# A change to a kernel

A Trainium2 kernel in Tile for eight cores. Each change is traced through the code before it is run; then its result is given, and at the end why.

## The inputs

From the reference program:

~~~python
kernel_name = 'mk_recurrent_d1_jaxref_r4_85f685'
_drawn_inputs = setup_float32
def setup_float32(seed: int=0):
    np.random.seed(seed)
    _w = jnp.asarray
    def _L0_attn_setup():
        import jax, jax.numpy as jnp
        import numpy as np
        B, S, D, H = (2, 512, 512, 16)
        HD = D // H
        NEG = jnp.float32(-1000000000.0)
        key = jax.random.key(0)
        ks = jax.random.split(key, 6)
        slopes = np.array([2 ** (-8.0 * (i + 1) / H) for i in range(H)], dtype=np.float32)
        return {'hidden_states': jax.random.normal(ks[0], (B, S, D), jnp.float32), 'qkv_w': jax.random.normal(ks[1], (3 * D, D), jnp.float32) * (1.0 / np.sqrt(D)), 'qkv_b': jax.random.normal(ks[2], (3 * D,), jnp.float32) * 0.01, 'out_w': jax.random.normal(ks[3], (D, D), jnp.float32) * (1.0 / np.sqrt(D)), 'out_b': jax.random.normal(ks[4], (D,), jnp.float32) * 0.01, 'alibi_slopes': jnp.asarray(slopes)}
    _L0_attn_in = _L0_attn_setup()
    def _L0_ffn_setup():
        import jax, jax.numpy as jnp
        import numpy as np
        B, S, H, E, K, I = (2, 256, 512, 32, 8, 192)
        key = jax.random.key(0)
        ks = jax.random.split(key, 5)
        scaled = lambda k, shp, fan: jax.random.normal(k, shp, jnp.float32) * fan ** (-0.5)
        return {'hidden_states': jax.random.normal(ks[0], (B, S, H), jnp.float32), 'router_w': scaled(ks[1], (E, H), H), 'w_gate': scaled(ks[2], (E, H, I), H), 'w_up': scaled(ks[3], (E, H, I), H), 'w_down': scaled(ks[4], (E, I, H), I)}
    _L0_ffn_in = _L0_ffn_setup()
    _d = {'L0_attn_hidden_states': _L0_attn_in['hidden_states'], 'L0_attn_qkv_w': _L0_attn_in['qkv_w'], 'L0_attn_qkv_b': _L0_attn_in['qkv_b'], 'L0_attn_out_w': _L0_attn_in['out_w'], 'L0_attn_out_b': _L0_attn_in['out_b'], 'L0_attn_alibi_slopes': _L0_attn_in['alibi_slopes'], 'L0_ffn_router_w': _L0_ffn_in['router_w'], 'L0_ffn_w_gate': _L0_ffn_in['w_gate'], 'L0_ffn_w_up': _L0_ffn_in['w_up'], 'L0_ffn_w_down': _L0_ffn_in['w_down']}
    _x0 = _d['L0_attn_hidden_states']
    _d['L0_attn_hidden_states'] = jax.random.normal(jax.random.fold_in(jax.random.key(0), 1), (2, 1024, 512), dtype=_x0.dtype)
    del _x0
    return _d
def setup_float32(seed=0):
    import zlib
    import numpy as np
    out = dict(_drawn_inputs(seed))
    spreads = {}
    factors = {'L0_attn_qkv_b': 40.9, 'L0_attn_out_b': 44.5}
    for name, (base, spread) in spreads.items():
        noise = np.random.default_rng([zlib.crc32(name.encode()), seed]).standard_normal(out[name].shape)
        drawn = base * np.exp(spread * noise) if base else spread * noise
        out[name] = jnp.asarray(drawn.astype(out[name].dtype))
    for name, factor in factors.items():
        out[name] = (out[name] * factor).astype(out[name].dtype)
    return out
def setup_inputs():
    return {k: jnp.asarray(v).astype(jnp.bfloat16) for k, v in setup_float32(0).items()}
~~~

## The kernel

This version passes the check below. Parts that the changes do not touch are left out, as marked.

~~~python
from contextlib import ExitStack
import ml_dtypes
import numpy as np
import concourse.bass as bass
import concourse.tile as tile
from concourse import mybir
from concourse.kernels.custom_comms.operand import DstId, remote_transfer
from concourse.libnrt import (
    TRN2_NUM_CORES_PER_NODE,
    PhysicalAddress,
    get_dma_mask_from_physical,
    logical_to_physical_core_id,
)
BF = mybir.dt.bfloat16
F32 = mybir.dt.float32
AF = mybir.ActivationFunctionType
ALU = mybir.AluOpType
AX = mybir.AxisListType
GROUPS = [list(range(8))]
EPS = 1e-5
SCALE = float(1.0 / np.sqrt(32.0))
CAP = 56
SHIFT = 40.0
LMIN = 1e7
LMAX = 1e32
def input_shard_spec():
    g = ("core_b", "hbm")
    return {
        "L0_ffn_w_gate": (g, None, None),
        "L0_ffn_w_up": (g, None, None),
        "L0_ffn_w_down": (g, None, None),
        "L0_attn_alibi_slopes": (g,),
    }
def _bf(a):
    return np.ascontiguousarray(a.astype(ml_dtypes.bfloat16))
def gather0(tc, cc, recv, dst, src, store):
    engs = [mybir.EngineType.Pool, mybir.EngineType.SP]
    for arm in tc.SwitchCoreId(engs, n=4 * TRN2_NUM_CORES_PER_NODE):
        base = arm.logical - arm.logical % 8
        phys = [logical_to_physical_core_id(base + r, arm.node_id_4, trn_type="TRN2") for r in range(8)]
        masks = [get_dma_mask_from_physical(p, phys[0]) for p in phys]
        rank = arm.logical % 8
        pa = PhysicalAddress.from_phys(phys[0])
        cc.remote_dma_fused(
            [
                remote_transfer(
                    dst_ids=[DstId(rid=pa.rid, pnc=pa.pnc)],
                    dma_engine_mask=masks[rank],
                    remote_sem=recv.sem,
                    src=src,
                    dst=dst[:, rank, :],
                )
            ]
        )
        if rank == 0:
            cc.wait_inc(recv, sum(bin(m).count("1") for m in masks), acquire=[dst])
            store()
def kernel(tc, ins, outs):
    nc = tc.nc
    x = ins["L0_attn_hidden_states"]
    qkvw = ins["L0_attn_qkv_w"]
    qkvb = ins["L0_attn_qkv_b"]
    outw = ins["L0_attn_out_w"]
    outb = ins["L0_attn_out_b"]
    slopes = ins["L0_attn_alibi_slopes"]
    rtw = ins["L0_ffn_router_w"]
# ... lines 67 to 72 left out
    grp = pid % 4
    ident_t = nc.inline_tensor(_bf(np.eye(128)), name="ident_t")
    tri_t = nc.inline_tensor(_bf(np.triu(np.ones((128, 128)), 1)), name="tri_t")
    with ExitStack() as st:
        st.enter_context(nc.allow_non_contiguous_dma(reason="layouts"))
        const = st.enter_context(tc.tile_pool(name="const", bufs=1))
        work = st.enter_context(tc.tile_pool(name="work", bufs=2))
        ps = st.enter_context(tc.tile_pool(name="ps", bufs=2, space=bass.MemoryType.PSUM))
        midst = ExitStack()
        mid = midst.enter_context(tc.tile_pool(name="mid", bufs=1))
        attst = ExitStack()
        att = attst.enter_context(tc.tile_pool(name="att", bufs=1))
        def T(shape, dt, name):
            return const.tile(shape, dt, name=name)
        def M(shape, dt, name):
            return mid.tile(shape, dt, name=name)
        def A(shape, dt, name):
            return att.tile(shape, dt, name=name)
        def P(name, tag, dt=F32, shape=(128, 512)):
            return ps.tile(list(shape), dt, name=name, tag=tag)
        xr = M([128, 8, 512], BF, "xr")
# ... lines 94 to 98 left out
        ident = T([128, 128], BF, "ident")
        nc.scalar.dma_start(out=ident[:], in_=ident_t[:, :])
        rwr = A([32, 512], BF, "rwr")
        nc.scalar.dma_start(out=rwr[:], in_=rtw[:, :])
        tri = T([128, 128], BF, "tri")
        nc.scalar.dma_start(out=tri[:], in_=tri_t[:, :])
        wraw = A([128, 3, 512], BF, "wraw")
        nc.sync.dma_start(
            out=wraw[:],
            in_=qkvw[:, :].rearrange("(j g r) d -> r g j d", j=3, g=4)[:, bass.ds(grp, 1), :, :].rearrange("r o j d -> r (o j) d"),
        )
# ... lines 110 to 115 left out
        wdA = M([128, 8, 512], BF, "wdA")
        wdB = M([128, 4, 512], BF, "wdB")
        for hf in range(2):
# ... lines 119 to 132 left out
        for j, src in ((0, wgd), (1, wud)):
# ... lines 134 to 138 left out
        owr = M([128, 4, 512], BF, "owr")
        nc.sync.dma_start(out=owr[:], in_=outw[:, :].rearrange("(n p) d -> p n d", p=128))
        obb = T([128, 512], BF, "obb")
        nc.sync.dma_start(out=obb[:], in_=outb[:].rearrange("(o n) -> o n", o=1).to_broadcast([128, 512]))
        xres = T([128, 2, 512], BF, "xres")
# ... lines 144 to 148 left out
        hA = M([128, 8, 8, 64], BF, "hA")
        hB = M([128, 4, 8, 64], BF, "hB")
        V = A([128, 8, 4, 33], BF, "V")
# ... lines 152 to 154 left out
        D = A([128, 4, 1024], BF, "D")
        xnA = xr
        xnT = M([128, 4, 1024], BF, "xnT")
        wT = T([128, 4, 3, 128], BF, "wT")
        rwT = T([128, 4, 32], BF, "rwT")
# ... lines 160 to 163 left out
        L = A([128, 8, 32], F32, "L")
# ... lines 165 to 172 left out
        Wo = T([128, 8, 8], BF, "Wo")
# ... lines 174 to 179 left out
        kT = A([128, 1024], BF, "kT")
        Sel = M([128, 8, 8, 64], BF, "Sel")
        Selw = M([128, 8, 8, 64], BF, "Selw")
        xg = M([128, 4, 8, 8, CAP], BF, "xg")
        owT = T([128, 4, 512], BF, "owT")
        oT = T([128, 8, 130], BF, "oT")
        rl = T([128, 8, 4], F32, "rl")
        SelT = xnT[:].rearrange("p a (b c) -> p a b c", b=8)
        def stats_dve(t):
            stt = work.tile([128, 6], F32, name="stt", bufs=3)
            nc.vector.bn_stats(stt[:], xr[:, t, :])
            return lambda: nc.vector.bn_aggr(mv[:, t, :], stt[:])
        def stats_act(t):
            i = t - 4
            nc.scalar.activation(junk[:], xr[:, t, :], AF.Copy, accum_out=ac[:, i, 0:1])
            nc.scalar.activation(junk[:], xr[:, t, :], AF.Square, accum_out=ac[:, i, 1:2])
        def stats_fix(t0, n):
            s_ = slice(t0, t0 + n)
            i_ = slice(t0 - 4, t0 - 4 + n)
            nc.vector.tensor_scalar(mv[:, s_, 0], ac[:, i_, 0], 1.0 / 512, None, op0=ALU.mult)
            m2 = work.tile([128, 4], F32, name="m2")
            nc.vector.tensor_tensor(m2[:, 0:n], mv[:, s_, 0], mv[:, s_, 0], op=ALU.mult)
            nc.vector.scalar_tensor_tensor(mv[:, s_, 1], ac[:, i_, 1], 1.0 / 512, m2[:, 0:n], op0=ALU.mult, op1=ALU.subtract)
        def rstd(t0, n):
            s_ = slice(t0, t0 + n)
            ve = work.tile([128, 4], F32, name="ve")
            nc.vector.tensor_scalar(ve[:, 0:n], mv[:, s_, 1], EPS, None, op0=ALU.add)
            nc.gpsimd.tensor_tensor(rs[:, s_], ve[:, 0:n], mhalf[:, 0:n], op=ALU.pow)
        def apply(t, eng=nc.vector):
            eng.tensor_scalar(xnA[:, t, :], xr[:, t, :], mv[:, t, 0:1], rs[:, t : t + 1], op0=ALU.subtract, op1=ALU.mult)
        def xpose(t, eng):
            pt = P("ptx", "mo"[t % 2], BF)
            for c in range(4):
                nc.tensor.transpose(pt[:, c * 128 : (c + 1) * 128], xnA[:, t, :].rearrange("p (n c) -> p c n", c=4)[:, c, :], ident[:])
            eng(xnT[:, :, t * 128 : (t + 1) * 128], pt[:].rearrange("p (c n) -> p c n", c=4))
        def wpose(j, eng):
            pt = P("ptw", "s", BF)
            for c in range(4):
                nc.tensor.transpose(pt[:, c * 128 : (c + 1) * 128], wraw[:, j, :].rearrange("p (n c) -> p c n", c=4)[:, c, :], ident[:])
            eng(wT[:, :, j, :], pt[:].rearrange("p (c n) -> p c n", c=4))
        def dtab(h):
            nc.scalar.activation(D[:, h, :], rel[:], AF.Exp, scale=slf[:, h : h + 1])
        def logits(hf):
            s4 = slice(hf * 4, hf * 4 + 4)
            lg = P("lg", "s", F32, (128, 4, 32))
            for tt in range(4):
                t = hf * 4 + tt
                for c in range(4):
                    nc.tensor.matmul(lg[:, tt, :], xnT[:, c, t * 128 : (t + 1) * 128], rwT[:, c, :], start=(c == 0), stop=(c == 3))
            return lambda: nc.vector.tensor_copy(L[:, s4, :], lg[:])
        def top8(hf):
            for t in range(hf * 4, hf * 4 + 4):
                nc.vector.max(t8[:, t, :], L[:, t, :])
        def strike(hf):
            for t in range(hf * 4, hf * 4 + 4):
                nc.vector.match_replace(Lr[:, t, :], t8[:, t, :], L[:, t, :], -3e38)
        def selo_(hf):
            s4 = slice(hf * 4, hf * 4 + 4)
            gs = bass.ds(grp * 8, 8)
            nc.vector.tensor_tensor(selo[:, s4, :], L[:, s4, gs], Lr[:, s4, gs], op=ALU.not_equal)
        def selall(hf):
            s4 = slice(hf * 4, hf * 4 + 4)
            nc.vector.tensor_tensor(sel[:, s4, :], L[:, s4, :], Lr[:, s4, :], op=ALU.not_equal)
            nc.gpsimd.tensor_tensor(Le[:, s4, :], L[:, s4, :], t8[:, s4, 0:1].to_broadcast([128, 4, 32]), op=ALU.subtract)
        def slots(hf):
            s4 = slice(hf * 4, hf * 4 + 4)
            pp = P("pp", "o", F32, (128, 4, 8))
            nc.tensor.matmul(pp[:], tri[:], selo[:, s4, :], start=True, stop=True)
            return lambda: nc.vector.scalar_tensor_tensor(pm[:, s4, :], pp[:], 1.0, selo[:, s4, :], op0=ALU.add, op1=ALU.mult)
        def slotb(hf):
            s4 = slice(hf * 4, hf * 4 + 4)
            nc.vector.tensor_scalar(pmb[:, s4, :], pm[:, s4, :], -1.0, None, op0=ALU.add)
        def wexp(hf):
            s4 = slice(hf * 4, hf * 4 + 4)
            nc.scalar.activation(Le[:, s4, :], Le[:, s4, :], AF.Exp)
            nc.gpsimd.tensor_tensor(Le[:, s4, :], Le[:, s4, :], sel[:, s4, :], op=ALU.mult)
        def wnorm(hf):
            s4 = slice(hf * 4, hf * 4 + 4)
            nc.vector.tensor_reduce(sm[:, s4], Le[:, s4, :], axis=AX.X, op=ALU.add)
            nc.vector.reciprocal(sm[:, s4], sm[:, s4])
            nc.gpsimd.tensor_tensor(
                Wo[:, s4, :], Le[:, s4, bass.ds(grp * 8, 8)], sm[:, s4].unsqueeze(2).to_broadcast([128, 4, 8]), op=ALU.mult
            )
        def mksel(t):
            nc.vector.tensor_tensor(
                Sel[:, t, :, :],
                io64[:].unsqueeze(1).to_broadcast([128, 8, 64]),
                pmb[:, t, :].unsqueeze(2).to_broadcast([128, 8, 64]),
                op=ALU.is_equal,
            )
        def mkselw(t):
            nc.gpsimd.tensor_tensor(Selw[:, t, :, :], Sel[:, t, :, :], Wo[:, t, :].unsqueeze(2).to_broadcast([128, 8, 64]), op=ALU.mult)
        def qk(j, hf, tag):
            cs = slice(hf * 512, hf * 512 + 512)
            pq = P("pq", tag)
            for c in range(4):
                nc.tensor.matmul(pq[:], wT[:, c, j, :], xnT[:, c, cs], start=(c == 0), stop=(c == 3))
            yield
            nc.scalar.activation(
                (qT, kT)[j][:, cs], pq[:], AF.Identity, bias=(qbs[:] if j == 0 else qbf[:, 1:2]), scale=(SCALE if j == 0 else 1.0)
            )
        def vproj(hf, eng, tag):
            pv = P("pv", tag, F32, (128, 4, 128))
            for tt in range(4):
                t = hf * 4 + tt
                for c in range(4):
                    nc.tensor.matmul(pv[:, tt, :], xnT[:, c, t * 128 : (t + 1) * 128], wT[:, c, 2, :], start=(c == 0), stop=(c == 3))
            yield
            eng(V[:, hf * 4 : hf * 4 + 4, :, 0:32], pv[:].rearrange("p t (h d) -> p t h d", h=4))
        def dispatch(t, c2):
            pg = P("pgt", "m", BF, (128, 2, 8, CAP))
            for ci in range(2):
                c = c2 * 2 + ci
                for e in range(8):
                    nc.tensor.transpose(
                        pg[:, ci, e, :], xnA[:, t, :].rearrange("p (n c) -> p c n", c=4)[:, c, :], Sel[:, t, e, 0:CAP]
                    )
            yield
            (nc.scalar.copy if c2 else nc.vector.tensor_copy)(xg[:, 2 * c2 : 2 * c2 + 2, :, t, :], pg[:])
        def selt(tp, tag):
            pt = P("pst", tag, BF, (128, 8, 128))
            for e in range(8):
                for i in range(2):
                    nc.tensor.transpose(pt[64 * i : 64 * i + 64, e, :], Selw[:, 2 * tp + i, e, :], ident[:])
            yield
            (nc.vector.tensor_copy if tp % 2 else nc.scalar.copy)(SelT[:, tp, :, :], pt[:])
        def mkow(n, tag, eng):
            pt = P("pto", tag, BF)
            for c in range(4):
                nc.tensor.transpose(pt[:, c * 128 : (c + 1) * 128], owr[:, n, c * 128 : (c + 1) * 128], ident[:])
            yield
            eng(owT[:, :, n * 128 : (n + 1) * 128], pt[:].rearrange("p (c n) -> p c n", c=4))
        NS = 8 * CAP
        hold = {}
        def gate(src, part, p, name):
            dst = work.tile([128, NS], BF, name=name, bufs=3)
            o = slice(0, 128) if part == "g" else slice(64, 128)
            s_ = slice(0, 128) if part == "g" else slice(0, 64)
            if p:
                th = work.tile([128, NS], BF, name="th")
                nc.scalar.activation(th[o, :], src[s_, :], AF.Tanh, scale=0.5)
                nc.vector.scalar_tensor_tensor(dst[o, :], th[o, :], 1.0, src[s_, :], op0=ALU.add, op1=ALU.mult)
            else:
                nc.scalar.activation(dst[o, :], src[s_, :], AF.Silu)
            return dst
        def gu(e, part, p, tag):
            ep, k = e // 2, e % 2
            pt = P("p" + part, tag, F32, (128, NS))
            for c in range(4):
                xe = xg[:, c, e, :, :].rearrange("p t s -> p (t s)")
                w = {"g": wgu[:, 0, e, c, 0:128], "u": wgu[:, 1, e, c, 0:128], "x": wx[:, e, c, :]}[part]
                nc.tensor.matmul(pt[:], w, xe, start=(c == 0), stop=(c == 3))
            yield
            half = 0.5 if p else 1.0
            if part == "g":
                hold[e] = gate(pt, "g", p, "sg")
            elif part == "u":
                nc.vector.scalar_tensor_tensor(
                    hA[:, e, :, 0:CAP],
                    hold.pop(e)[:].rearrange("p (t s) -> p t s", t=8),
                    half,
                    pt[:].rearrange("p (t s) -> p t s", t=8),
                    op0=ALU.mult,
                    op1=ALU.mult,
                )
            else:
                sx = gate(pt, "x", p, "sx")
                nc.vector.scalar_tensor_tensor(
                    hB[64 * k : 64 * k + 64, ep, :, 0:CAP],
                    sx[64:128, :].rearrange("p (t s) -> p t s", t=8),
                    half,
                    pt[64:128, :].rearrange("p (t s) -> p t s", t=8),
                    op0=ALU.mult,
                    op1=ALU.mult,
                )
        oacs = {}
        pts = {}
        def geom(qh, kb):
            off = max(0, kb * 128 - qh * 512)
            return off, 512 - off
# ... lines 360 to 373 left out
        def expo(s, pss):
            n = geom(s[0], s[1])[1]
            pT = att.tile([128, 2, 512], BF, name="pT", bufs=6)
            pts[s] = pT
            nc.scalar.activation(pT[:, :, 0:n], pss[:, :, 0:n], AF.Exp, bias=shf[:])
        def weigh(qh, kb, hp):
            off, n = geom(qh, kb)
            j0 = qh * 512 + off - kb * 128
            pT = pts[qh, kb, hp]
            nc.vector.tensor_tensor(pT[:, :, 0:n], pT[:, :, 0:n], D[:, hp * 2 : hp * 2 + 2, j0 : j0 + n], op=ALU.mult)
# ... lines 384 to 401 left out
        def onorm(qh):
            oac = oacs.pop(qh)
            for i in range(2):
                qs = slice(qh * 4 + 2 * i, qh * 4 + 2 * i + 2)
                nc.vector.reciprocal(rl[:, qs, :], oac[i][:, :, :, 32])
                on = work.tile([128, 2, 4, 32], BF, name="on", bufs=4)
                ons[qh, i] = on
                nc.vector.tensor_tensor(
                    on[:], oac[i][:, :, :, 0:32], rl[:, qs, :].unsqueeze(3).to_broadcast([128, 2, 4, 32]), op=ALU.mult
                )
        def ounit(qh, i, tag):
            qs = slice(qh * 4 + 2 * i, qh * 4 + 2 * i + 2)
            po = P("pot", tag, BF, (128, 2, 128))
            for k in range(2):
                nc.tensor.transpose(po[:, k, :], ons[qh, i][:, k, :, :].rearrange("p h d -> p (h d)"), ident[:])
            yield
            nc.scalar.activation(oT[:, qs, 0:128], po[:], AF.Identity, bias=qbf[:, 2:3])
        def okmoe():
            nc.vector.tensor_scalar(okt[:, 0:64], pm[:].rearrange("p t e -> p (t e)"), float(CAP), None, op0=ALU.is_le)
            yield
        def okatt():
            rlf = rl[:].rearrange("p q h -> p (q h)")
            nc.vector.tensor_scalar(okt[:, 64:96], rlf, 1.0 / LMAX, None, op0=ALU.is_ge)
            nc.vector.scalar_tensor_tensor(okt[:, 64:96], rlf, 1.0 / LMIN, okt[:, 64:96], op0=ALU.is_le, op1=ALU.mult)
            nc.vector.tensor_reduce(nbad[:], okt[:], axis=AX.X, op=ALU.add)
            nc.vector.tensor_scalar(
                oT[:, :, 128:129], nbad[:].unsqueeze(1).to_broadcast([128, 8, 1]), -1.0, 96.0, op0=ALU.mult, op1=ALU.add
            )
            yield
        def fin_gen(g):
            for _ in g:
                pass
        V_, S_ = nc.vector.tensor_copy, nc.scalar.copy
        ENGS = {mybir.EngineType.PE, mybir.EngineType.Activation, mybir.EngineType.DVE, mybir.EngineType.Pool}
        with tc.manual_schedule(engines=ENGS):
# ... lines 437 to 443 left out
            pt = P("ptr", "s", BF, (128, 128))
            for c in range(4):
                nc.tensor.transpose(pt[:, c * 32 : (c + 1) * 32], rwr[:].rearrange("p (n c) -> p c n", c=4)[:, c, :], ident[0:32, 0:32])
            nc.scalar.copy(rwT[:], pt[:].rearrange("p (c n) -> p c n", c=4))
# ... lines 448 to 473 left out
            xpose(2, S_)
            xpose(3, V_)
            wpose(0, S_)
            wpose(1, V_)
# ... lines 478 to 483 left out
            wpose(2, S_)
            xpose(4, S_)
            xpose(5, V_)
            xpose(6, S_)
# ... lines 488 to 526 left out
        NE_T = 5
        steps = [(qh, kb, hp) for qh in range(2) for kb in range(4 * (qh + 1)) for hp in range(2)]
        ds = [[dispatch(t, c2) for c2 in range(2)] for t in range(8)]
        fills = ds[0:3] + [[qk(0, 1, "m"), qk(1, 1, "m")], [vproj(1, V_, "m")]] + ds[3:8]
        fills += [[gu(e, p, True, "m")] for e in range(NE_T) for p in "gux"]
        NF = len(fills) - 3 * NE_T
        LAG = 2
        with tc.manual_schedule(engines=ENGS):
# ... lines 535 to 583 left out
        ypool = midst.enter_context(tc.tile_pool(name="ypool", bufs=1))
        y = ypool.tile([128, 8, 4, 512], BF, name="y")
        def down(ep, th):
            pds = [P("pd", "s", F32, (128, 2, 512)) for _ in range(2)]
            for i in range(2):
                tp = 2 * th + i
                for k in range(2):
                    e = 2 * ep + k
                    nc.tensor.matmul(
                        pds[i][:, k, :], hA[:, e, 2 * tp : 2 * tp + 2, :].rearrange("p t s -> p (t s)"), wdA[:, e, :], start=True, stop=False
                    )
            for i in range(2):
                tp = 2 * th + i
                for k in range(2):
                    ks = slice(64 * k, 64 * k + 64)
                    nc.tensor.matmul(
                        pds[i][:, k, :], hB[ks, ep, 2 * tp : 2 * tp + 2, :].rearrange("p t s -> p (t s)"), wdB[ks, ep, :], start=False, stop=True
                    )
            yield
            nc.vector.tensor_copy(y[:, 2 * ep : 2 * ep + 2, 2 * th, :], pds[0][:])
            nc.scalar.copy(y[:, 2 * ep : 2 * ep + 2, 2 * th + 1, :], pds[1][:])
        with tc.manual_schedule(engines=ENGS):
            G = lambda e, p, t: gu(e, p, False, t)
            units = [
                G(5, "g", "m"), down(0, 0), G(5, "u", "m"), ounit(1, 0, "o"), ounit(1, 1, "o"), down(0, 1), okmoe(), okatt(), G(5, "x", "m"),
                mkow(0, "o", V_), mkow(1, "o", S_), down(1, 0), G(6, "g", "m"), mkow(2, "o", V_), mkow(3, "o", S_), down(1, 1),
                G(6, "u", "m"), G(6, "x", "o"), down(2, 0), G(7, "g", "m"), selt(0, "o"), down(2, 1), G(7, "u", "m"), selt(1, "o"),
                G(7, "x", "m"), selt(2, "o"), selt(3, "m"), down(3, 0), down(3, 1),
# ... lines 612 to 620 left out
        with tc.collective(replica_groups=GROUPS, shared_outs=[oR[:]], sems=1) as cc:
            (rs_,) = cc.sems
            inc = cc.remote_dma_broadcast_einops(oR[:], oT[:], remote_sem=rs_, rearrange="R p S f -> S p R f")
            cc.wait_inc(rs_, inc, acquire=[oR[:]])
        partv = xr[:].rearrange("p t d -> p (t d)").rearrange("p (h s f) -> p h s f", h=2, s=8)
        pR = T([128, 2, 8, 256], BF, "pR")
        al = xg[:].rearrange("p c e t s -> p (c e t s)")[:, 0:8192].rearrange("p (h b r f) -> p h b r f", h=2, b=2, r=8)
        fin = T([128, 2, 2, 256], BF, "fin")
        sS = T([128, 2, 512], BF, "sS")
        def combine(hf, tp, eng):
            cs = slice(hf * 256, hf * 256 + 256)
            pc = P("pc", "s", F32, (128, 2, 512))
            for e in range(8):
                for i in range(2):
                    ks = slice(64 * i, 64 * i + 64)
                    nc.tensor.matmul(pc[:, i, 0:256], SelT[ks, tp, e, :], y[ks, e, tp, cs], start=(e == 0), stop=(e == 7))
            eng(partv[:, hf, 2 * tp : 2 * tp + 2, :], pc[:, :, 0:256])
        def swap(cc, hf):
            inc = cc.remote_dma_broadcast_einops(
                pR[:, hf, :, :], partv[:, hf, :, :], remote_sem=cc.sems[hf], rearrange="R p S f -> S p R f"
            )
            cc.wait_inc(cc.sems[hf], inc, acquire=[pR[:, hf, :, :]])
        def outproj(b):
            po = P("po", "o")
            for g in range(4):
                nc.tensor.matmul(po[:], oR[:, b * 4 + g, 0:128], owT[:, g, :], start=(g == 0), stop=(g == 3))
            nc.vector.tensor_tensor(sS[:, b, :], po[:], obb[:], op=ALU.add)
        def final(hf, src, b):
            cs = slice(hf * 256, hf * 256 + 256)
            a = work.tile([128, 256], BF, name="a")
            nc.scalar.activation(a[:], src, AF.Silu)
            a2 = work.tile([128, 256], BF, name="a2")
            nc.vector.tensor_tensor(a2[:], a[:], sS[:, b, cs], op=ALU.mult)
            nc.vector.tensor_tensor(fin[:, hf, b, :], a2[:], xres[:, b, cs], op=ALU.add)
        def store(hf, b):
            cs = slice(hf * 256, hf * 256 + 256)
            nc.sync.dma_start(out=out[b, :, cs].rearrange("(t p) d -> p t d", p=128), in_=al[:, hf, b])
        MAN = ENGS - {mybir.EngineType.Pool}
        with tc.collective(replica_groups=GROUPS, shared_outs=[pR[:], al], sems=6) as cc:
            def gather(hf, b):
                gather0(tc, cc, cc.sems[2 + 2 * hf + b], al[:, hf, b], fin[:, hf, b], lambda: store(hf, b))
# ... lines 662 to 665 left out
            prv = pR[:, 0, :, :].rearrange("p (b u v) f -> p b u v f", b=2, u=2)
            f2s = []
            with tc.manual_schedule(engines=MAN):
                outproj(0)
                outproj(1)
                combine(1, 0, V_)
                combine(1, 1, S_)
                combine(1, 2, V_)
                combine(1, 3, S_)
            swap(cc, 1)
            with tc.manual_schedule(engines=MAN):
                for b in range(2):
                    f1 = work.tile([128, 2, 256], F32, name="f1")
                    f2 = work.tile([128, 256], F32, name="f2")
                    nc.vector.tensor_tensor(f1[:], prv[:, b, 0], prv[:, b, 1], op=ALU.add)
                    nc.vector.tensor_tensor(f2[:], f1[:, 0], f1[:, 1], op=ALU.add)
                    f2s.append(f2)
                    final(0, f2[:], b)
            gather(0, 0)
            gather(0, 1)
            with tc.manual_schedule(engines=MAN):
                for b in range(2):
                    pf = P("pf", "m", F32, (128, 256))
                    for g in range(4):
                        nc.tensor.matmul(pf[:], ident[:], pR[:, 1, b * 4 + g, :], start=(g == 0), stop=(g == 3))
                    final(1, pf[:], b)
# ... lines 692 to 696 left out
            gather(1, 0)
            gather(1, 1)
        flag = nc.values_load(flagt[0:1, 0:1], min_val=0, max_val=2**20)
        with tc.If(flag > 0):
            pRf = pR[:].rearrange("p h s f -> p (h s f)").rearrange("p (s f) -> p s f", s=8)
            alf = al.rearrange("p h b r f -> p (h b r f)").rearrange("p (r f) -> p r f", r=8)
            finf = fin[:].rearrange("p h b f -> p (h b f)").rearrange("p (b f) -> p b f", b=2)
            fbst = ExitStack()
            fb = fbst.enter_context(tc.tile_pool(name="fb", bufs=1))
# ... lines 706 to 708 left out
            for t in range(8):
                fst = fb.tile([128, 6], F32, name="fst", bufs=2)
                fmv = fb.tile([128, 2], F32, name="fmv", bufs=2)
                frs = fb.tile([128, 1], F32, name="frs", bufs=2)
# ... lines 713 to 717 left out
                pt = P("fpx", "o", BF)
                for c in range(4):
                    nc.tensor.transpose(pt[:, c * 128 : (c + 1) * 128], xnA[:, t, :].rearrange("p (n c) -> p c n", c=4)[:, c, :], ident[:])
                nc.scalar.copy(fxT[:, :, t * 128 : (t + 1) * 128], pt[:].rearrange("p (c n) -> p c n", c=4))
            fsel = Sel[:].rearrange("p t e s -> p (t e s)")
            fselw = Selw[:].rearrange("p t e s -> p (t e s)")
# ... lines 724 to 728 left out
            for hf in range(2):
                cs = slice(hf * 512, hf * 512 + 512)
                for j, dst in ((0, fq), (1, fk)):
                    pq = P("fpq", "m")
                    for c in range(4):
                        nc.tensor.matmul(pq[:], wT[:, c, j, :], fxT[:, c, cs], start=(c == 0), stop=(c == 3))
                    nc.vector.tensor_scalar(dst[:, cs], pq[:], qbf[:, j : j + 1], (SCALE if j == 0 else 1.0), op0=ALU.add, op1=ALU.mult)
                pv = P("fpv", "m", F32, (128, 4, 128))
                for tt in range(4):
                    t = hf * 4 + tt
                    for c in range(4):
                        nc.tensor.matmul(pv[:, tt, :], fxT[:, c, t * 128 : (t + 1) * 128], wT[:, c, 2, :], start=(c == 0), stop=(c == 3))
                nc.scalar.copy(fV[:, hf * 4 : hf * 4 + 4, :], pv[:])
            frel = fb.tile([128, 1024], F32, name="frel")
            nc.gpsimd.iota(frel[:], pattern=[[1, 1024]], base=-896, channel_multiplier=-1, allow_small_or_imprecise_dtypes=True)
            for qb in range(8):
                w = (qb + 1) * 128
                fo = fb.tile([128, 4, 32], BF, name="fo", bufs=2)
                for h in range(4):
# ... lines 748 to 757 left out
                    sc = fb.tile([128, 1024], F32, name="sc")
# ... lines 759 to 764 left out
                    nm = fb.tile([128, 1], F32, name="nm", bufs=2)
                    nc.vector.tensor_reduce(nm[:], sc[:, 0:w], axis=AX.X, op=ALU.max)
                    nc.vector.tensor_scalar(nm[:], nm[:], -1.0, None, op0=ALU.mult)
                    fl = fb.tile([128, 1], F32, name="fl", bufs=2)
# ... lines 769 to 783 left out
            wof = fb.tile([128, 8, 8], F32, name="wof")
            nc.vector.tensor_copy(wof[:], Wo[:])
            fpart = y[:, 0:2, :, :].rearrange("p e t n -> p (e t) n")
            for hf in range(2):
# ... lines 788 to 805 left out
                for tt in range(4):
                    t = hf * 4 + tt
                    ts_ = slice(tt * 128, tt * 128 + 128)
                    acc = fb.tile([128, 1024], F32, name="sc")[:, 0:512]
# ... lines 810 to 820 left out
            with tc.collective(replica_groups=GROUPS, shared_outs=[oR[:], pRf, alf], sems=3) as cc:
                i0 = cc.remote_dma_broadcast_einops(oR[:], oT[:], remote_sem=cc.sems[0], rearrange="R p S f -> S p R f")
                i1 = cc.remote_dma_broadcast_einops(pRf, fpart, remote_sem=cc.sems[1], rearrange="R p S f -> S p R f")
                cc.wait_inc(cc.sems[0], i0, acquire=[oR[:]])
                cc.wait_inc(cc.sems[1], i1, acquire=[pRf])
                for b in range(2):
                    outproj(b)
# ... lines 828 to 830 left out
                    fa = fb.tile([128, 512], BF, name="fa")
# ... lines 832 to 834 left out
                i2 = cc.remote_dma_broadcast_einops(alf, finf.rearrange("p b n -> p (b n)"), remote_sem=cc.sems[2], repeat="R p f -> S p R f")
                cc.wait_inc(cc.sems[2], i2, acquire=[alf])
            for b in range(2):
                nc.sync.dma_start(out=out[b, :, :].rearrange("(t p) d -> p t d", p=128), in_=alf[:, :, b * 512 : b * 512 + 512])
# ... lines 839 to 841 left out
~~~

## The check

Each version is built for the chip and then run in the instruction-level simulator with its race detector on. The run must end, and the outputs must be finite and agree with the reference within bounds. A version can fail by a data race, a semaphore race, a deadlock, NaN or inf, wrong values, a read of memory that it has not written, or a refusal by the build. The simulator fills memory that was never written with NaN and refuses most reads of bytes that still belong to an earlier tile. Tile gives a tile its slot at its first write; tiles of one tag take their slots in the order in which the code first writes them, while other ready work may be reordered; a deadlock over slots is found when the kernel is built. The race detector takes semaphore waits and drains, with what follows from them, as order. Queue order serves between TensorE's matmuls and transposes, except in the row-tile case below; on another engine it does not order a compute instruction's write after an earlier compute instruction's read, whatever the distance. It also counts as data races, when nothing orders them, two engines on one PSUM bank and 32-partition quadrant, reads included; two matmuls from different row tiles of one tiling mode into one bank and quadrant; and two Pool instructions in which different Q7 cores both read or both write the same 16 partitions, the cores being counted from each operand's start partition. A wait on an engine's compute instruction covers its earlier compute instructions. Most reads of SBUF or PSUM bytes last written under another tensor's name are refused, padding included.

## Change 1, to the kernel above

~~~diff
--- before.py
+++ after.py
@@ -23,6 +23,7 @@
 SHIFT = 40.0
 LMIN = 1e7
 LMAX = 1e32
+PIECES = [(0, 256), (256, 256)]
 def input_shard_spec():
     g = ("core_b", "hbm")
     return {
@@ -98,15 +99,13 @@
         nc.scalar.dma_start(out=slb[:], in_=slopes[:].rearrange("(o n) -> o n", o=1).to_broadcast([128, 4]))
         ident = T([128, 128], BF, "ident")
         nc.scalar.dma_start(out=ident[:], in_=ident_t[:, :])
-        rwr = A([32, 512], BF, "rwr")
-        nc.scalar.dma_start(out=rwr[:], in_=rtw[:, :])
+        rwT = T([128, 4, 32], BF, "rwT")
+        nc.scalar.dma_start_transpose(out=rwT[:], in_=rtw[:, :])
+        wT = T([128, 3, 4, 128], BF, "wT")
+        for j in range(3):
+            nc.scalar.dma_start_transpose(out=wT[:, j, :, :], in_=qkvw[bass.ds(grp * 128 + j * 512, 128), :])
         tri = T([128, 128], BF, "tri")
         nc.scalar.dma_start(out=tri[:], in_=tri_t[:, :])
-        wraw = A([128, 3, 512], BF, "wraw")
-        nc.sync.dma_start(
-            out=wraw[:],
-            in_=qkvw[:, :].rearrange("(j g r) d -> r g j d", j=3, g=4)[:, bass.ds(grp, 1), :, :].rearrange("r o j d -> r (o j) d"),
-        )
         qkb = T([128, 3], BF, "qkb")
         nc.sync.dma_start(
             out=qkb[:],
@@ -136,8 +135,8 @@
                     out=wx[:, :, c, 64 * j : 64 * j + 64],
                     in_=src[:, :, 128:192].rearrange("e (p c) i -> c p e i", c=4)[c],
                 )
-        owr = M([128, 4, 512], BF, "owr")
-        nc.sync.dma_start(out=owr[:], in_=outw[:, :].rearrange("(n p) d -> p n d", p=128))
+        owT = T([128, 4, 512], BF, "owT")
+        nc.sync.dma_start_transpose(out=owT[:], in_=outw[:, :])
         obb = T([128, 512], BF, "obb")
         nc.sync.dma_start(out=obb[:], in_=outb[:].rearrange("(o n) -> o n", o=1).to_broadcast([128, 512]))
         xres = T([128, 2, 512], BF, "xres")
@@ -155,8 +154,6 @@
         D = A([128, 4, 1024], BF, "D")
         xnA = xr
         xnT = M([128, 4, 1024], BF, "xnT")
-        wT = T([128, 4, 3, 128], BF, "wT")
-        rwT = T([128, 4, 32], BF, "rwT")
         mv = A([128, 8, 2], F32, "mv")
         ac = A([128, 4, 2], F32, "ac")
         rs = A([128, 8], F32, "rs")
@@ -179,9 +176,8 @@
         qT = A([128, 1024], BF, "qT")
         kT = A([128, 1024], BF, "kT")
         Sel = M([128, 8, 8, 64], BF, "Sel")
-        Selw = M([128, 8, 8, 64], BF, "Selw")
+        Selw = M([128, 4, 8, 2, 64], BF, "Selw")
         xg = M([128, 4, 8, 8, CAP], BF, "xg")
-        owT = T([128, 4, 512], BF, "owT")
         oT = T([128, 8, 130], BF, "oT")
         rl = T([128, 8, 4], F32, "rl")
         SelT = xnT[:].rearrange("p a (b c) -> p a b c", b=8)
@@ -210,13 +206,8 @@
         def xpose(t, eng):
             pt = P("ptx", "mo"[t % 2], BF)
             for c in range(4):
-                nc.tensor.transpose(pt[:, c * 128 : (c + 1) * 128], xnA[:, t, :].rearrange("p (n c) -> p c n", c=4)[:, c, :], ident[:])
+                nc.tensor.transpose(pt[:, c * 128 : (c + 1) * 128], xnA[:, t, c * 128 : (c + 1) * 128], ident[:])
             eng(xnT[:, :, t * 128 : (t + 1) * 128], pt[:].rearrange("p (c n) -> p c n", c=4))
-        def wpose(j, eng):
-            pt = P("ptw", "s", BF)
-            for c in range(4):
-                nc.tensor.transpose(pt[:, c * 128 : (c + 1) * 128], wraw[:, j, :].rearrange("p (n c) -> p c n", c=4)[:, c, :], ident[:])
-            eng(wT[:, :, j, :], pt[:].rearrange("p (c n) -> p c n", c=4))
         def dtab(h):
             nc.scalar.activation(D[:, h, :], rel[:], AF.Exp, scale=slf[:, h : h + 1])
         def logits(hf):
@@ -268,12 +259,12 @@
                 op=ALU.is_equal,
             )
         def mkselw(t):
-            nc.gpsimd.tensor_tensor(Selw[:, t, :, :], Sel[:, t, :, :], Wo[:, t, :].unsqueeze(2).to_broadcast([128, 8, 64]), op=ALU.mult)
+            nc.gpsimd.tensor_tensor(Selw[:, t // 2, :, t % 2, :], Sel[:, t, :, :], Wo[:, t, :].unsqueeze(2).to_broadcast([128, 8, 64]), op=ALU.mult)
         def qk(j, hf, tag):
             cs = slice(hf * 512, hf * 512 + 512)
             pq = P("pq", tag)
             for c in range(4):
-                nc.tensor.matmul(pq[:], wT[:, c, j, :], xnT[:, c, cs], start=(c == 0), stop=(c == 3))
+                nc.tensor.matmul(pq[:], wT[:, j, c, :], xnT[:, c, cs], start=(c == 0), stop=(c == 3))
             yield
             nc.scalar.activation(
                 (qT, kT)[j][:, cs], pq[:], AF.Identity, bias=(qbs[:] if j == 0 else qbf[:, 1:2]), scale=(SCALE if j == 0 else 1.0)
@@ -283,7 +274,7 @@
             for tt in range(4):
                 t = hf * 4 + tt
                 for c in range(4):
-                    nc.tensor.matmul(pv[:, tt, :], xnT[:, c, t * 128 : (t + 1) * 128], wT[:, c, 2, :], start=(c == 0), stop=(c == 3))
+                    nc.tensor.matmul(pv[:, tt, :], xnT[:, c, t * 128 : (t + 1) * 128], wT[:, 2, c, :], start=(c == 0), stop=(c == 3))
             yield
             eng(V[:, hf * 4 : hf * 4 + 4, :, 0:32], pv[:].rearrange("p t (h d) -> p t h d", h=4))
         def dispatch(t, c2):
@@ -296,19 +287,8 @@
                     )
             yield
             (nc.scalar.copy if c2 else nc.vector.tensor_copy)(xg[:, 2 * c2 : 2 * c2 + 2, :, t, :], pg[:])
-        def selt(tp, tag):
-            pt = P("pst", tag, BF, (128, 8, 128))
-            for e in range(8):
-                for i in range(2):
-                    nc.tensor.transpose(pt[64 * i : 64 * i + 64, e, :], Selw[:, 2 * tp + i, e, :], ident[:])
-            yield
-            (nc.vector.tensor_copy if tp % 2 else nc.scalar.copy)(SelT[:, tp, :, :], pt[:])
-        def mkow(n, tag, eng):
-            pt = P("pto", tag, BF)
-            for c in range(4):
-                nc.tensor.transpose(pt[:, c * 128 : (c + 1) * 128], owr[:, n, c * 128 : (c + 1) * 128], ident[:])
-            yield
-            eng(owT[:, :, n * 128 : (n + 1) * 128], pt[:].rearrange("p (c n) -> p c n", c=4))
+        def selt(tp):
+            nc.sync.dma_start_transpose(out=SelT[:, tp, :, :], in_=Selw[:, tp, :, :, :].rearrange("p e i s -> p (e i s)"))
         NS = 8 * CAP
         hold = {}
         def gate(src, part, p, name):
@@ -441,10 +421,6 @@
             nc.gpsimd.iota(rel[:], pattern=[[-1, 1024]], base=0, channel_multiplier=1, allow_small_or_imprecise_dtypes=True)
             nc.vector.tensor_copy(slf[:], slb[:])
             nc.vector.tensor_scalar(rel[:, 0:128], rel[:, 0:128], 0.0, None, op0=ALU.min)
-            pt = P("ptr", "s", BF, (128, 128))
-            for c in range(4):
-                nc.tensor.transpose(pt[:, c * 32 : (c + 1) * 32], rwr[:].rearrange("p (n c) -> p c n", c=4)[:, c, :], ident[0:32, 0:32])
-            nc.scalar.copy(rwT[:], pt[:].rearrange("p (c n) -> p c n", c=4))
             dtab(0)
             dtab(1)
             a0 = stats_dve(0)
@@ -473,15 +449,12 @@
             rstd(4, 4)
             xpose(2, S_)
             xpose(3, V_)
-            wpose(0, S_)
-            wpose(1, V_)
             l0 = logits(0)
             apply(4)
             apply(5)
             apply(7, nc.gpsimd)
             apply(6)
             l0()
-            wpose(2, S_)
             xpose(4, S_)
             xpose(5, V_)
             xpose(6, S_)
@@ -581,34 +554,43 @@
             onorm(1)
             carry = pend[0] if pend else None
         attst.close()
+        for tp in range(4):
+            selt(tp)
         ypool = midst.enter_context(tc.tile_pool(name="ypool", bufs=1))
         y = ypool.tile([128, 8, 4, 512], BF, name="y")
-        def down(ep, th):
-            pds = [P("pd", "s", F32, (128, 2, 512)) for _ in range(2)]
+        def down(ep, th, wide=True):
+            if wide:
+                pds = [P("pd", "s", F32, (128, 2, 512)) for _ in range(2)]
+                o = [[pds[i][:, k, :] for k in range(2)] for i in range(2)]
+            else:
+                pds = [[P("pd1", "mo"[i]) for k in range(2)] for i in range(2)]
+                o = [[pds[i][k][:] for k in range(2)] for i in range(2)]
             for i in range(2):
                 tp = 2 * th + i
                 for k in range(2):
                     e = 2 * ep + k
-                    nc.tensor.matmul(
-                        pds[i][:, k, :], hA[:, e, 2 * tp : 2 * tp + 2, :].rearrange("p t s -> p (t s)"), wdA[:, e, :], start=True, stop=False
-                    )
+                    nc.tensor.matmul(o[i][k], hA[:, e, 2 * tp : 2 * tp + 2, :].rearrange("p t s -> p (t s)"), wdA[:, e, :], start=True, stop=False)
             for i in range(2):
                 tp = 2 * th + i
                 for k in range(2):
                     ks = slice(64 * k, 64 * k + 64)
                     nc.tensor.matmul(
-                        pds[i][:, k, :], hB[ks, ep, 2 * tp : 2 * tp + 2, :].rearrange("p t s -> p (t s)"), wdB[ks, ep, :], start=False, stop=True
+                        o[i][k], hB[ks, ep, 2 * tp : 2 * tp + 2, :].rearrange("p t s -> p (t s)"), wdB[ks, ep, :], start=False, stop=True
                     )
             yield
-            nc.vector.tensor_copy(y[:, 2 * ep : 2 * ep + 2, 2 * th, :], pds[0][:])
-            nc.scalar.copy(y[:, 2 * ep : 2 * ep + 2, 2 * th + 1, :], pds[1][:])
+            if wide:
+                nc.vector.tensor_copy(y[:, 2 * ep : 2 * ep + 2, 2 * th, :], pds[0][:])
+                nc.scalar.copy(y[:, 2 * ep : 2 * ep + 2, 2 * th + 1, :], pds[1][:])
+            else:
+                for i in range(2):
+                    nc.vector.tensor_copy(y[:, 2 * ep, 2 * th + i, :], o[i][0])
+                    nc.scalar.copy(y[:, 2 * ep + 1, 2 * th + i, :], o[i][1])
         with tc.manual_schedule(engines=ENGS):
             G = lambda e, p, t: gu(e, p, False, t)
             units = [
-                G(5, "g", "m"), down(0, 0), G(5, "u", "m"), ounit(1, 0, "o"), ounit(1, 1, "o"), down(0, 1), okmoe(), okatt(), G(5, "x", "m"),
-                mkow(0, "o", V_), mkow(1, "o", S_), down(1, 0), G(6, "g", "m"), mkow(2, "o", V_), mkow(3, "o", S_), down(1, 1),
-                G(6, "u", "m"), G(6, "x", "o"), down(2, 0), G(7, "g", "m"), selt(0, "o"), down(2, 1), G(7, "u", "m"), selt(1, "o"),
-                G(7, "x", "m"), selt(2, "o"), selt(3, "m"), down(3, 0), down(3, 1),
+                G(5, "g", "m"), down(0, 0), G(5, "u", "m"), ounit(1, 0, "o"), ounit(1, 1, "o"), down(0, 1), okmoe(), okatt(),
+                G(5, "x", "m"), down(1, 0), G(6, "g", "o"), down(1, 1), G(6, "u", "o"), G(6, "x", "m"), down(2, 0),
+                G(7, "g", "m"), G(7, "u", "m"), G(7, "x", "o"), down(2, 1), down(3, 0, False), down(3, 1),
             ]
             pend = carry
             for u in units:
@@ -622,85 +604,82 @@
             (rs_,) = cc.sems
             inc = cc.remote_dma_broadcast_einops(oR[:], oT[:], remote_sem=rs_, rearrange="R p S f -> S p R f")
             cc.wait_inc(rs_, inc, acquire=[oR[:]])
-        partv = xr[:].rearrange("p t d -> p (t d)").rearrange("p (h s f) -> p h s f", h=2, s=8)
-        pR = T([128, 2, 8, 256], BF, "pR")
-        al = xg[:].rearrange("p c e t s -> p (c e t s)")[:, 0:8192].rearrange("p (h b r f) -> p h b r f", h=2, b=2, r=8)
-        fin = T([128, 2, 2, 256], BF, "fin")
+        partf = xr[:].rearrange("p t d -> p (t d)")
+        pR = T([128, 4096], BF, "pR")
+        al = xg[:].rearrange("p c e t s -> p (c e t s)")[:, 0:8192]
+        fin = T([128, 1024], BF, "fin")
         sS = T([128, 2, 512], BF, "sS")
-        def combine(hf, tp, eng):
-            cs = slice(hf * 256, hf * 256 + 256)
+        def piece(buf, k, n):
+            c0, w = PIECES[k]
+            return buf[:, n * c0 : n * (c0 + w)].rearrange("p (n f) -> p n f", n=n)
+        def combine(k, tp, eng):
+            c0, w = PIECES[k]
             pc = P("pc", "s", F32, (128, 2, 512))
             for e in range(8):
                 for i in range(2):
                     ks = slice(64 * i, 64 * i + 64)
-                    nc.tensor.matmul(pc[:, i, 0:256], SelT[ks, tp, e, :], y[ks, e, tp, cs], start=(e == 0), stop=(e == 7))
-            eng(partv[:, hf, 2 * tp : 2 * tp + 2, :], pc[:, :, 0:256])
-        def swap(cc, hf):
-            inc = cc.remote_dma_broadcast_einops(
-                pR[:, hf, :, :], partv[:, hf, :, :], remote_sem=cc.sems[hf], rearrange="R p S f -> S p R f"
-            )
-            cc.wait_inc(cc.sems[hf], inc, acquire=[pR[:, hf, :, :]])
+                    nc.tensor.matmul(pc[:, i, 0:w], SelT[ks, tp, e, :], y[ks, e, tp, c0 : c0 + w], start=(e == 0), stop=(e == 7))
+            eng(piece(partf, k, 8)[:, 2 * tp : 2 * tp + 2, :], pc[:, :, 0:w])
+        def swap(cc, k):
+            dst = piece(pR, k, 8)
+            inc = cc.remote_dma_broadcast_einops(dst, piece(partf, k, 8), remote_sem=cc.sems[k], rearrange="R p S f -> S p R f")
+            cc.wait_inc(cc.sems[k], inc, acquire=[dst])
         def outproj(b):
             po = P("po", "o")
             for g in range(4):
                 nc.tensor.matmul(po[:], oR[:, b * 4 + g, 0:128], owT[:, g, :], start=(g == 0), stop=(g == 3))
             nc.vector.tensor_tensor(sS[:, b, :], po[:], obb[:], op=ALU.add)
-        def final(hf, src, b):
-            cs = slice(hf * 256, hf * 256 + 256)
-            a = work.tile([128, 256], BF, name="a")
-            nc.scalar.activation(a[:], src, AF.Silu)
-            a2 = work.tile([128, 256], BF, name="a2")
-            nc.vector.tensor_tensor(a2[:], a[:], sS[:, b, cs], op=ALU.mult)
-            nc.vector.tensor_tensor(fin[:, hf, b, :], a2[:], xres[:, b, cs], op=ALU.add)
-        def store(hf, b):
-            cs = slice(hf * 256, hf * 256 + 256)
-            nc.sync.dma_start(out=out[b, :, cs].rearrange("(t p) d -> p t d", p=128), in_=al[:, hf, b])
+        def final(k):
+            c0, w = PIECES[k]
+            cs = slice(c0, c0 + w)
+            pf = P("pf", "m", F32, (128, 2, w))
+            rv = piece(pR, k, 8).rearrange("p (b g) f -> p b g f", b=2)
+            for g in range(4):
+                nc.tensor.matmul(pf[:], ident[:], rv[:, :, g, :], start=(g == 0), stop=(g == 3))
+            a = work.tile([128, 2, 256], BF, name="a")
+            nc.scalar.activation(a[:, :, 0:w], pf[:], AF.Silu)
+            nc.vector.tensor_tensor(a[:, :, 0:w], a[:, :, 0:w], sS[:, :, cs], op=ALU.mult)
+            nc.vector.tensor_tensor(piece(fin, k, 2), a[:, :, 0:w], xres[:, :, cs], op=ALU.add)
+        def store(k):
+            c0, w = PIECES[k]
+            src = piece(al, k, 16).rearrange("p (r b) f -> p r b f", r=8)
+            for b in range(2):
+                nc.sync.dma_start(out=out[b, :, c0 : c0 + w].rearrange("(t p) d -> p t d", p=128), in_=src[:, :, b, :])
         MAN = ENGS - {mybir.EngineType.Pool}
-        with tc.collective(replica_groups=GROUPS, shared_outs=[pR[:], al], sems=6) as cc:
-            def gather(hf, b):
-                gather0(tc, cc, cc.sems[2 + 2 * hf + b], al[:, hf, b], fin[:, hf, b], lambda: store(hf, b))
+        NPC = len(PIECES)
+        with tc.collective(replica_groups=GROUPS, shared_outs=[pR[:], al], sems=2 * NPC) as cc:
+            def gather(k):
+                dst = piece(al, k, 16).rearrange("p (r b) f -> p r (b f)", r=8)
+                gather0(tc, cc, cc.sems[NPC + k], dst, piece(fin, k, 2).rearrange("p b f -> p (b f)"), lambda: store(k))
             with tc.manual_schedule(engines=MAN):
                 for tp in range(4):
                     combine(0, tp, (V_, S_)[tp % 2])
             swap(cc, 0)
-            prv = pR[:, 0, :, :].rearrange("p (b u v) f -> p b u v f", b=2, u=2)
-            f2s = []
             with tc.manual_schedule(engines=MAN):
                 outproj(0)
                 outproj(1)
-                combine(1, 0, V_)
-                combine(1, 1, S_)
-                combine(1, 2, V_)
-                combine(1, 3, S_)
-            swap(cc, 1)
+                for k in range(1, NPC):
+                    for tp in range(4):
+                        combine(k, tp, (V_, S_)[tp % 2])
+                    if k < NPC - 1:
+                        swap(cc, k)
+                    final(k - 1)
+            swap(cc, NPC - 1)
+            gather(0)
             with tc.manual_schedule(engines=MAN):
-                for b in range(2):
-                    f1 = work.tile([128, 2, 256], F32, name="f1")
-                    f2 = work.tile([128, 256], F32, name="f2")
-                    nc.vector.tensor_tensor(f1[:], prv[:, b, 0], prv[:, b, 1], op=ALU.add)
-                    nc.vector.tensor_tensor(f2[:], f1[:, 0], f1[:, 1], op=ALU.add)
-                    f2s.append(f2)
-                    final(0, f2[:], b)
-            gather(0, 0)
-            gather(0, 1)
-            with tc.manual_schedule(engines=MAN):
-                for b in range(2):
-                    pf = P("pf", "m", F32, (128, 256))
-                    for g in range(4):
-                        nc.tensor.matmul(pf[:], ident[:], pR[:, 1, b * 4 + g, :], start=(g == 0), stop=(g == 3))
-                    final(1, pf[:], b)
+                final(NPC - 1)
                 pk = P("pk", "o", F32, (128, 2))
                 nc.vector.tensor_reduce(nbad[:], oR[:, :, 128], axis=AX.X, op=ALU.add)
                 nc.vector.tensor_copy(fsum[:], nbad[:])
                 nc.tensor.matmul(pk[0:1, 0:1], ones[:], fsum[:], start=True, stop=True)
                 nc.vector.tensor_copy(flagt[:], pk[0:1, 0:1])
-            gather(1, 0)
-            gather(1, 1)
+            for k in range(1, NPC):
+                gather(k)
         flag = nc.values_load(flagt[0:1, 0:1], min_val=0, max_val=2**20)
         with tc.If(flag > 0):
-            pRf = pR[:].rearrange("p h s f -> p (h s f)").rearrange("p (s f) -> p s f", s=8)
-            alf = al.rearrange("p h b r f -> p (h b r f)").rearrange("p (r f) -> p r f", r=8)
-            finf = fin[:].rearrange("p h b f -> p (h b f)").rearrange("p (b f) -> p b f", b=2)
+            pRf = pR[:].rearrange("p (s f) -> p s f", s=8)
+            alf = al.rearrange("p (r f) -> p r f", r=8)
+            finf = fin[:].rearrange("p (b f) -> p b f", b=2)
             fbst = ExitStack()
             fb = fbst.enter_context(tc.tile_pool(name="fb", bufs=1))
             fxT = xg[:].rearrange("p c e t s -> p (c e t s)")[:, 8192:12288].rearrange("p (c n) -> p c n", c=4)
@@ -715,12 +694,13 @@
                 nc.vector.tensor_scalar(frs[:], fmv[:, 1:2], EPS, None, op0=ALU.add)
                 nc.gpsimd.tensor_tensor(frs[:], frs[:], mhalf[:, 0:1], op=ALU.pow)
                 nc.vector.tensor_scalar(xr[:, t, :], xr[:, t, :], fmv[:, 0:1], frs[:], op0=ALU.subtract, op1=ALU.mult)
-                pt = P("fpx", "o", BF)
-                for c in range(4):
-                    nc.tensor.transpose(pt[:, c * 128 : (c + 1) * 128], xnA[:, t, :].rearrange("p (n c) -> p c n", c=4)[:, c, :], ident[:])
-                nc.scalar.copy(fxT[:, :, t * 128 : (t + 1) * 128], pt[:].rearrange("p (c n) -> p c n", c=4))
+                for dst, xs in ((xnT, lambda c: xr[:, t, c * 128 : (c + 1) * 128]), (fxT, lambda c: xr[:, t, :].rearrange("p (n c) -> p c n", c=4)[:, c, :])):
+                    pt = P("fpx", "o", BF)
+                    for c in range(4):
+                        nc.tensor.transpose(pt[:, c * 128 : (c + 1) * 128], xs(c), ident[:])
+                    nc.scalar.copy(dst[:, :, t * 128 : (t + 1) * 128], pt[:].rearrange("p (c n) -> p c n", c=4))
             fsel = Sel[:].rearrange("p t e s -> p (t e s)")
-            fselw = Selw[:].rearrange("p t e s -> p (t e s)")
+            fselw = Selw[:].rearrange("p t e i s -> p (t e i s)")
             fq, fk = fsel[:, 0:1024], fsel[:, 1024:2048]
             fV = fsel[:, 2048:3072].rearrange("p (t n) -> p t n", t=8)
             pb = fselw[:, 0:1024]
@@ -731,13 +711,13 @@
                 for j, dst in ((0, fq), (1, fk)):
                     pq = P("fpq", "m")
                     for c in range(4):
-                        nc.tensor.matmul(pq[:], wT[:, c, j, :], fxT[:, c, cs], start=(c == 0), stop=(c == 3))
+                        nc.tensor.matmul(pq[:], wT[:, j, c, :], xnT[:, c, cs], start=(c == 0), stop=(c == 3))
                     nc.vector.tensor_scalar(dst[:, cs], pq[:], qbf[:, j : j + 1], (SCALE if j == 0 else 1.0), op0=ALU.add, op1=ALU.mult)
                 pv = P("fpv", "m", F32, (128, 4, 128))
                 for tt in range(4):
                     t = hf * 4 + tt
                     for c in range(4):
-                        nc.tensor.matmul(pv[:, tt, :], fxT[:, c, t * 128 : (t + 1) * 128], wT[:, c, 2, :], start=(c == 0), stop=(c == 3))
+                        nc.tensor.matmul(pv[:, tt, :], xnT[:, c, t * 128 : (t + 1) * 128], wT[:, 2, c, :], start=(c == 0), stop=(c == 3))
                 nc.scalar.copy(fV[:, hf * 4 : hf * 4 + 4, :], pv[:])
             frel = fb.tile([128, 1024], F32, name="frel")
             nc.gpsimd.iota(frel[:], pattern=[[1, 1024]], base=-896, channel_multiplier=-1, allow_small_or_imprecise_dtypes=True)
~~~

### Trace

1. The hunks, in order.
   - `PIECES` is a new constant, two column pieces of 256.
   - `rwT` and `wT` are filled by `nc.scalar.dma_start_transpose`. `rwr` and `wraw` go, and `wT` becomes `[128, 3, 4, 128]`.
   - `owT` is filled by `nc.sync.dma_start_transpose`, and `owr` goes.
   - `Selw` becomes `[128, 4, 8, 2, 64]`.
   - `xpose` takes contiguous 128-column chunks. `wpose`, `mkow` and the `ptr` transposes go. `qk` and `vproj` index `wT` as `[j, c]`.
   - `selt` becomes an SP transpose DMA, issued after `attst.close()`.
   - `down` gains a narrow form on tags m and o, and the unit list is reordered.
   - The tail works on `piece(...)` views with 4 semaphores, and `final` handles both batches.
   - The fallback fills both `xnT` and `fxT`.

2. Does the contraction order still agree? `xpose` now gives `xnT[p, c, t]` = feature `c*128+p`. `rwT` and `wT` come from a `[rows, 512]` source into `[128, 4, rows]`, whose chunk c holds features `c*128+p`. The readers `logits`, `qk`, `vproj` and the fallback's q, k and v matmuls pair it with these two. `dispatch` keeps `"p (n c) -> p c n"` on `xnA`, and the expert weights keep their `"e (p c) i"` load. The two orders never meet in one matmul.

3. Which rows does `wT` load? The old view `(j g r)` with g=4 and r=128 put row `j*512 + grp*128 + r` in slot j. The new start is `grp * 128 + j * 512`, length 128. For grp=3, j=2 it is 1408 to 1535, the last row of 1536. In bounds and equal.

4. Are the transposes legal? The Trainium skill's DMA page ("DMA: Bandwidth & Descriptors") asks for an SP or ACT queue, a 2-byte dtype, an SBUF destination, a partition dimension that is a multiple of 16 and 32-byte alignment. Sources are `[32,512]`, `[128,512]`, `[512,512]` and `[128,1024]`, all bf16. The smallest run of `rwT` is 32 elements, 64 bytes, and the `SelT` slices start at multiples of 2048 bytes. What remains is `grp` as a register offset on the ACT queue: the printed code used it on SP, DVE and Pool, and the lines making `pid` are left out. No printed line forbids it.

5. That page also warns that two transposing streams in flight corrupt each other without an error. Here ACT carries four and SP carries one plus four. Tile serializes transposes across streams, and against collectives and remote sends, so SP's `owT` waits for ACT's group. ACT's four wait for no SP transpose that is issued later, so no cycle forms.

6. Does `selt` deliver the same contents? The source flattened is `e*128 + i*64 + s`, so chunk e, partition `64*i+s` receives `Selw[:, tp, e, i, s]`. The old code wrote `pt[64*i : 64*i+64, e]` from `Selw[:, 2*tp+i, e]`. `mkselw(t)` writes `[t//2, :, t%2, :]`: t=0 gives (0,0), t=5 gives (2,1), t=7 gives (3,1). All 1024 columns per tp are written, given the eight calls, which are left out.

7. Can `selt` overwrite `xnT` too early? `SelT` is a view of `xnT`. Its last reads, `qk(.., 1)` and `vproj(1)`, stand in `fills`, before `attst.close()`. The DMA follows in program order and Tile tracks the write after read on that tile, so it waits for the PE. `combine` then waits for the DMA. Closed by tile access history, not by a queue.

8. Does `owT` still match `outproj`? Before, `owT[p, c, n*128+q]` was `outw[n*128+q, c*128+p]`. The new transpose yields the same index. It is written once from DRAM, before any reader.

9. Do the PSUM slots cycle? Tag s has two slots of 4 KiB, tags m and o two of 2 KiB each: 8 banks. The loop lines are partly left out; each generator issues its matmuls, then yields, and the removed list used the same form, with one unit pending.
   - First: `down(0,0)` takes both s slots and is drained after `G(5,"u")` is issued; `down(0,1)` comes later.
   - Middle: `down(1,0)`, `G(6,"g","o")`, `down(1,1)`: one unit stands between, so both s slots are drained. `G(7,"g","m")` and `G(7,"u","m")` take two m slots, after `G(6,"x","m")` was drained behind `down(2,0)`.
   - Last: `down(3,0,False)` takes two m and two o slots. The pending unit is then `down(2,1)` on s, and `G(7,"x","o")` is already drained. `down(3,1)` takes s after `down(2,1)` is drained.
   Nothing waits on a slot whose release is emitted behind it.

10. Are experts ready for `down`? `down(2,0)` needs 4 and 5: 4 is in `fills` (`NE_T = 5`), 5 drained earlier. `down(3,0)` needs 6 and 7: `G(7,"x")` is drained once `down(2,1)` is issued, so the writes to `hB` precede it.

11. Do row tiles collide? In narrow `down`, `ks` of k=0 and k=1 are different row tiles, and each k has its own `pd1` tile, hence its own bank. In `combine`, i selects one of two banks of `pc`. The skill's warning concerns different row tiles in one bank, which neither form makes.

12. Piece arithmetic: `pR` pieces are columns 0–2047 and 2048–4095; `fin` 0–511 and 512–1023; `al` 0–4095 and 4096–8191. `dst[:, rank, :]` is 512 wide, and `src` is 512 wide. `store` reads `(r b)` with r as the row block, and `fin` has b outermost, so rank r's b part lands in `out[b, r*128+p, c0:c0+w]`.

13. Does `final` sum properly? `rv[:, :, g, :]` is `[128, 2, 256]`, 512 columns, one bank of fp32. Four matmuls with start only at g=0 sum sources `b*4+g`. `sS` and `xres` are sliced on both b with the same columns. The in-place multiply on `a` is elementwise at equal addresses.

14. Semaphores: swaps use 0 and 1, gathers 2 and 3, `sems=4`. Each receives one round per collective, and rank 0 awaits the sum over eight masks on its own semaphore. `final(0)` is emitted after `swap(cc, 0)` with its acquire, and `gather(0)` after `final(0)`. The last collective in the fallback has its own three.

15. Fallback: `xnT` is free there after `combine`; `fxT` keeps the interleaved order for the experts, while q, k and v read the contiguous `xnT`. Hidden fallback lines cannot be checked. Space falls: `owr`, `wraw` and `rwr` are gone.

16. Weighing: no fault follows from the printed lines. The riskiest new access is the `selt` DMA over `xnT`, closed by Tile's tracking of the view; the next is the register offset in the ACT transposes, which stays a small build risk. The forecast is a pass.

Verdict before the run: it passes the check (chance of passing: 75 in 100).

### Result

The version passed the check.

## Why change 1 passed

A near version read memory that it had not written, or went out of bounds:

~~~text
concourse.bass_interp.WorkerFailure: Worker process crashed during simulation: 1 (exit code 1), 2 (exit code 1), 3 (exit code 1), 4 (exit code 1), 5 (exit code 1), 6 (exit code 1), 7 (exit code 1), 8 (exit code 1)
Worker 1 raised RuntimeError: Attempt to read data for sbuf tensor hB_165 (id: 25) accessed memory that's partially uninitialized
(The other workers' errors are in this exception's `raised`, and on stderr.)
~~~

From that version to this one (the hunks that bear on the fault; 4 others are left out):

~~~diff
--- before.py
+++ after.py
@@ -558,13 +559,16 @@
         ypool = midst.enter_context(tc.tile_pool(name="ypool", bufs=1))
         y = ypool.tile([128, 8, 4, 512], BF, name="y")
-        def down(ep, th):
-            pds = [P("pd", "s", F32, (128, 2, 512)) for _ in range(2)]
+        def down(ep, th, wide=True):
+            if wide:
+                pds = [P("pd", "s", F32, (128, 2, 512)) for _ in range(2)]
+                o = [[pds[i][:, k, :] for k in range(2)] for i in range(2)]
+            else:
+                pds = [[P("pd1", "mo"[i]) for k in range(2)] for i in range(2)]
+                o = [[pds[i][k][:] for k in range(2)] for i in range(2)]
             for i in range(2):
                 tp = 2 * th + i
                 for k in range(2):
                     e = 2 * ep + k
-                    nc.tensor.matmul(
-                        pds[i][:, k, :], hA[:, e, 2 * tp : 2 * tp + 2, :].rearrange("p t s -> p (t s)"), wdA[:, e, :], start=True, stop=False
-                    )
+                    nc.tensor.matmul(o[i][k], hA[:, e, 2 * tp : 2 * tp + 2, :].rearrange("p t s -> p (t s)"), wdA[:, e, :], start=True, stop=False)
             for i in range(2):
                 tp = 2 * th + i
@@ -572,16 +576,20 @@
                     ks = slice(64 * k, 64 * k + 64)
                     nc.tensor.matmul(
-                        pds[i][:, k, :], hB[ks, ep, 2 * tp : 2 * tp + 2, :].rearrange("p t s -> p (t s)"), wdB[ks, ep, :], start=False, stop=True
+                        o[i][k], hB[ks, ep, 2 * tp : 2 * tp + 2, :].rearrange("p t s -> p (t s)"), wdB[ks, ep, :], start=False, stop=True
                     )
             yield
-            nc.vector.tensor_copy(y[:, 2 * ep : 2 * ep + 2, 2 * th, :], pds[0][:])
-            nc.scalar.copy(y[:, 2 * ep : 2 * ep + 2, 2 * th + 1, :], pds[1][:])
+            if wide:
+                nc.vector.tensor_copy(y[:, 2 * ep : 2 * ep + 2, 2 * th, :], pds[0][:])
+                nc.scalar.copy(y[:, 2 * ep : 2 * ep + 2, 2 * th + 1, :], pds[1][:])
+            else:
+                for i in range(2):
+                    nc.vector.tensor_copy(y[:, 2 * ep, 2 * th + i, :], o[i][0])
+                    nc.scalar.copy(y[:, 2 * ep + 1, 2 * th + i, :], o[i][1])
         with tc.manual_schedule(engines=ENGS):
             G = lambda e, p, t: gu(e, p, False, t)
             units = [
-                G(5, "g", "m"), down(0, 0), G(5, "u", "m"), ounit(1, 0, "o"), ounit(1, 1, "o"), down(0, 1), okmoe(), okatt(), G(5, "x", "m"),
-                down(1, 0), G(6, "g", "m"), down(1, 1),
-                G(6, "u", "m"), G(6, "x", "o"), down(2, 0), G(7, "g", "m"), down(2, 1), G(7, "u", "m"),
-                G(7, "x", "m"), down(3, 0), down(3, 1),
+                G(5, "g", "m"), down(0, 0), G(5, "u", "m"), ounit(1, 0, "o"), ounit(1, 1, "o"), down(0, 1), okmoe(), okatt(),
+                G(5, "x", "m"), down(1, 0), G(6, "g", "o"), down(1, 1), G(6, "u", "o"), G(6, "x", "m"), down(2, 0),
+                G(7, "g", "m"), G(7, "u", "m"), G(7, "x", "o"), down(2, 1), down(3, 0, False), down(3, 1),
             ]
             pend = carry
~~~

The place most easily broken is the unit order around the last expert. Each generator issues its matmuls, yields, and is drained only after the next unit's matmuls are issued. The loop is partly left out, but the near version's message fits this.

Near list: `G(7, "x", "m"), down(3, 0), down(3, 1)`. `down(3, 0)` issues its matmuls on `hB[ks, ep, ...]` with ep=3 while `G(7,"x")` is pending. That pending half holds the only printed write of `hB[64:128, 3]`, columns `0:CAP` (e=7: ep=3, k=1). Expert 6's half, partitions 0–63, was already drained. The read precedes its writer in program order, so Tile has no producer to wait for, hence "sbuf tensor hB_165 ... partially uninitialized". The kernel before the change had `selt(2, "o"), selt(3, "m")` between the two; turning `selt` into DMAs removed that distance.

This version writes `G(7, "x", "o"), down(2, 1), down(3, 0, False), down(3, 1)`. Issuing `down(2, 1)`, which needs only experts 4 and 5, drains `G(7,"x")` first. The narrow form uses two m and two o slots, so `down(3, 0)` need not wait for the s slots `down(2, 1)` still holds. The deciding rule, that a read must follow its write in program order, comes from the check and the message.

The trace in hindsight. Step 10 decided it: "`G(7,"x")` is drained once `down(2,1)` is issued, so the writes to `hB` precede it", exactly the order the near version lacked. Step 9 closed the slots for that order correctly. Step 16 ranked the `selt` DMA over `xnT` and the `grp` offset in the ACT transposes as riskiest; the near run shows the thinner margin was the single unit between `G(7,"x")` and `down(3,0)`. The pass settles for build and simulator the register offset of step 4, and that the transposes of step 5 build and end without a deadlock; the chip's behaviour with these transposes is not run. Steps 6, 9 and 15 rested partly on left-out lines: the `mkselw` calls, the unit loop and the fallback.

To carry over. When units are removed from a list whose evacuations lag one unit behind their matmuls, recheck that each consumer whose matmuls, issued before its yield, read the operand still has at least one other unit between it and the unit whose second half writes that operand.
